# A change to a kernel

A Trainium2 kernel in raw Bass for eight cores. Each change is traced through the code before it is run; then its result is given, and at the end why.

## The inputs

From the reference program:

~~~python
kernel_name = 'mk_flamingo_gated_d2_seqx_r4_2a418d'
~~~

The reference program's inputs, by name, type and shape, before any split over the cores:

~~~text
x: float32 [8, 100, 256]
ctx_768: float32 [8, 361, 192]
mask_BxS2_bk0: bool [8, 361]
g_xattn: float32 [2]
g_ffn: float32 [2]
L0_xattn_Wq: float32 [256, 512]
L0_xattn_Wk: float32 [192, 512]
L0_xattn_Wv: float32 [192, 512]
L0_xattn_Wo: float32 [512, 256]
L0_xattn_bo: float32 [256]
L0_ffn_wf: float32 [256, 256]
L0_ffn_uf: float32 [256, 256]
L0_ffn_bf: float32 [256]
L0_ffn_wi: float32 [256, 256]
L0_ffn_ui: float32 [256, 256]
L0_ffn_bi: float32 [256]
L0_ffn_wc: float32 [256, 256]
L0_ffn_uc: float32 [256, 256]
L0_ffn_bc: float32 [256]
L0_ffn_wo: float32 [256, 256]
L0_ffn_uo: float32 [256, 256]
L0_ffn_bo: float32 [256]
L0_ffn_in_c: float32 [256]
L1_xattn_ln_x_g: float32 [192]
L1_xattn_ln_x_b: float32 [192]
L1_xattn_ln_l_g: float32 [256]
L1_xattn_ln_l_b: float32 [256]
L1_xattn_qn_g: float32 [64]
L1_xattn_kn_g: float32 [64]
L1_xattn_Wq: float32 [256, 256]
L1_xattn_Wkv: float32 [512, 192]
L1_xattn_Wlkv: float32 [512, 256]
L1_xattn_Wo: float32 [256, 256]
L1_xattn_bo: float32 [256]
L1_ffn_router_w: float32 [32, 256]
L1_ffn_router_bias: float32 [32]
L1_ffn_gate_w: float32 [32, 128, 256]
L1_ffn_up_w: float32 [32, 128, 256]
L1_ffn_down_w: float32 [32, 256, 128]
L1_ffn_sgate_w: float32 [512, 256]
L1_ffn_sup_w: float32 [512, 256]
L1_ffn_sdown_w: float32 [256, 512]
~~~

## The kernel

This version passes the check below. Parts that the changes do not touch are left out, as marked.

~~~python
import concourse.bass as bass
from concourse import mybir
from contextlib import ExitStack
NCORES = 8
NB = 8
S = 100
D = 256
KD = D // 128
C = 192
CR = C - 128
L = 361
LE = L + 1
LT = 3
LP = LT * 128
LR = L - 2 * 128
H0 = 8
H1 = 4
DH = 64
I0 = H0 * DH
I1 = H1 * DH
NK1 = LP + S
NE = 32
NSH = 4
GROUP = 4
NGROUPS = (NSH + NE) // GROUP
PART = GROUP * D
EARLY_GROUPS = 2
BIG = 1e30
HEADS0 = NB * H0
LNX_G, LNX_B, LNL_G, LNL_B, QN_G, KN_G, IN_C, BF, BI, BC = 0, 2, 4, 6, 8, 9, 10, 12, 14, 16
NCOLS = 18
WF_, WI_, WC_, OVER_CELL, WO_, UO_ = 0, 1, 2, 3, 6, 7
# ... lines 33 to 39 left out
        for n, (key, kind) in enumerate(seq):
# ... lines 41 to 48 left out
    def bank(self, key):
        return self.banks[self.at[key]]
    def done(self, key):
        return self.at[key] + 1
    def emptied(self, key):
        return self.count[key]
    def before(self, key):
        at = self.at[key]
        same = [n for n in range(at) if self.banks[n] is self.banks[at]]
        return self.left[same[-1]] if same else None
def build(nc, x, own, ctx, ctx_t, mask, rows, cols, w0, wo0, wffn, wlat, wctx, wo1, wrt, wmoe, ident_in, out):
    F = mybir.dt.float32
    R = mybir.dt.float32r
    BF16 = mybir.dt.bfloat16
    ALU = mybir.AluOpType
    ACT = mybir.ActivationFunctionType
    AX = mybir.AxisListType
    with ExitStack() as stack, ExitStack() as early, ExitStack() as late:
        def sb(name, shape, dt=F, where=stack):
            return where.enter_context(nc.sbuf_tensor(name, shape, dt))
        def sem(name):
            return stack.enter_context(nc.semaphore(name))
        ident = sb("ident", [128, 128])
        ROWS = 4 + NE
# ... lines 73 to 76 left out
        half_bias = sb("half_bias", [128, 4])
# ... lines 78 to 86 left out
        X = sb("X", [S, NB, D])
# ... lines 88 to 91 left out
        MV = sb("MV", [S, 4, NB, 2])
        RS = sb("RS", [S, 4, NB])
        P = sb("P", [S, 3, 512])
# ... lines 95 to 100 left out
        WF = sb("WF", [128, 8, KD, D])
        xT2 = sb("xT2", [128, 2, KD, S])
        xT2o = sb("xT2o", [128, KD, S])
        cell2 = sb("cell2", [128, 2, KD, S])
        gate_fi = sb("gate_fi", [128, 2 * KD, S])
# ... lines 106 to 116 left out
        mvc = sb("mvc", [128, LT, 2])
        rstdc = sb("rstdc", [128, LT])
        ssk = sb("ssk", [128, LT * H1])
        rk = sb("rk", [128, LT * H1])
        def chunks(ap, k):
            return ap.rearrange("p (k n) -> p k n", k=k)
# ... lines 123 to 125 left out
        def in_slot1(lo, n, k):
            return chunks(w_raw[1][:, lo:lo + n], k)
# ... lines 128 to 131 left out
        W0H = sb("W0H", [128, 3, KD, I0], R, early)
# ... lines 133 to 139 left out
        qT0 = [sb(n, [128, 2, 4, 2 * S], R, early) for n in ("qT0H", "qT0L")]
        kT0 = [sb(n, [128, 2, 4, LE], R, early) for n in ("kT0H", "kT0L")]
# ... lines 142 to 170 left out
        bank = [stack.enter_context(nc.psum_tensor(f"bank{i}", [128, 512], F)) for i in range(8)]
        def part(g, p):
            return w_raw[g][:, p * PART:(p + 1) * PART]
# ... lines 174 to 194 left out
         logd, lsub, lexp, w_done, gate_d, up_d, sild, hidd, downd, summed) = (sems[n] for n in names)
        ld_ct = [sem("ld_ct0"), sem("ld_ct1")]
        ld_we = [sem(f"ld_we{g}") for g in range(NGROUPS)]
        def beside0(b, h):
            n = b + 1
            table = {0: [("xt", n), ("k", n, 0)], 1: [("x1", b - 2), ("q", n, 0)], 2: [("ot", b - 1), ("k", n, 1)],
                     3: [("gf", b - 2), ("k", n, 2)], 4: [("wo", b - 1), ("gc", b - 2)], 5: [("q", n, 1), ("k", n, 3)],
                     6: [("v", n, 0), ("v", n, 1)], 7: [("v", n, 2)]}
            keys = [key for key in table[h] if 0 <= key[1] < NB and (key[0] not in ("xt", "q") or key[1] % 2 == 0)]
            if b in (2, 4, 6) and h in (1, 5, 7):
                keys.append(({2: "ct", 4: "kv", 6: "kt"}[b], (1, 5, 7).index(h)))
            return keys
        BEFORE0 = [("k", 0, 0), ("k", 0, 1), ("xt", 0), ("k", 0, 2), ("k", 0, 3), ("q", 0, 0), ("q", 0, 1), ("v", 0, 0)]
        FIRST0 = [("v", 0, 1), ("v", 0, 2)]
        AFTER0 = [("x1", NB - 2), ("ot", NB - 1), ("gf", NB - 2), ("wo", NB - 1), ("gc", NB - 2), ("x1", NB - 1), ("gf", NB - 1), ("gc", NB - 1)]
        def left_by(key):
            if key[0] == "v":
                return "dve" if key[2] == LT - 1 else "act"
            if key[0] in ("wo", "ct"):
                return "dve"
            return "act" if key[0] in ("x1", "gf", "gc", "kv", "kt") else "both"
        J1 = Jobs([bank[i] for i in (4, 5, 0, 1, 6, 7, 0, 1)], [bank[6], bank[0], bank[1]],
                  [(key, left_by(key)) for key in BEFORE0 + FIRST0 + [k for b in range(NB) for h in range(H0) for k in beside0(b, h)] + AFTER0])
        SBANK = [bank[2], bank[3]]
        AHEAD = len(SBANK)
        SB1 = [bank[2], bank[3], bank[0], bank[1]]
        PB1 = [bank[4], bank[5], bank[6], bank[7]]
        ZT, OT, YT = [bank[3], bank[0]], [bank[3], bank[4]], [bank[1], bank[3]]
        GATE, UP, DOWN = [bank[4], bank[5]], [bank[6], bank[7]], [bank[0], bank[1], bank[2], bank[3]]
        SUMS = 1 + NE
# ... lines 225 to 227 left out
            def load_ct(b):
                s = b % 2
                if b >= 2:
                    sp.wait_ge(ct_split, b - 1)
                sp.dma_start(cT[:, s, :, :], ctx_t[:, b, :].rearrange("(k p) n -> p k n", p=128)).then_inc(ld_ct[s], 16)
            def as_rows(w):
                return w.rearrange("(k p) n -> p k n", p=128)
            def load_group(g):
                sp.dma_start(w_raw[g][:, :], wmoe[g, :, :]).then_inc(ld_we[g], 16)
# ... lines 237 to 270 left out
        def _(pool):
            chain = [0]
            def own_result(ins):
                chain[0] += 1
                ins.then_inc(plink, 1)
                pool.wait_ge(plink, chain[0])
            def power(dst, src, width):
                return pool.tensor_tensor(dst, src, nhalf[0:dst.shape[0], 0:width], ALU.pow)
            pool.dma_start(rowb[:, 0:4], rows[0:4].partition_broadcast(128)).then_inc(ld_small, 16)
            pool.dma_start(bob[:, 0, :], rows[4:4 + D].partition_broadcast(S)).then_inc(ld_small, 16)
            pool.dma_start(colv[:, :], cols).then_inc(ld_small, 16)
            pool.dma_start(ownb[:, :], own).then_inc(ld_small, 16)
            pool.dma_start(bob[:, 1, :], rows[4 + 2 * D:4 + 3 * D].partition_broadcast(S)).then_inc(ld_small, 16)
# ... lines 284 to 289 left out
            def split_ct(b):
                s = b % 2
                pool.wait_ge(ld_ct[s], 16 * (b // 2 + 1))
                pool.wait_ge(ct_split, b)
                if b >= 2:
                    pool.wait_ge(j1, J1.done(("v", b - 2, LT - 1)))
                own_result(pool.tensor_tensor(cTs[0][:, s, :, :], cT[:, s, :, :], unit[:, 0:1].unsqueeze(2).broadcast_to([128, 2, LE]), ALU.mult))
                pool.tensor_tensor(cTs[1][:, s, :, :], cT[:, s, :, :], cTs[0][:, s, :, :].bitcast(F), ALU.subtract).then_inc(ct_split, 1)
            pool.wait_ge(init, 4)
            def power0(b):
                pool.wait_ge(st0, b + 1)
                power(RS[:, 0, b:b + 1], MV[:, 0, b, 1:2], 1).then_inc(rs0, 1)
            def power1(b):
                pool.wait_ge(st1, b + 1)
                power(RS[:, 1, b:b + 1], MV[:, 1, b, 1:2], 1).then_inc(rs1, 1)
            def choose(dst, src, b, done):
                width = src.shape[0]
                if b == 0:
                    pool.tensor_scalar(dst, src, ownb[0:width, 0:1], None, ALU.mult).then_inc(done, 1)
                else:
                    n = 1
# ... lines 311 to 319 left out
            def choose_x(b):
                pool.wait_ge(e1v, J1.emptied(("wo", b))[1])
                choose(Xo[:, :], X[:, b, :], b, own_x)
            def choose_t(b):
                pool.wait_ge(e1a, J1.emptied(("x1", b))[1])
                choose(xT2o[:, :, :], xT2[:, b % 2, :, :], b, own_t)
# ... lines 326 to 329 left out
            own_result(pool.tensor_tensor(Wkv0L[:, 1, :], src[:, 0, :], W0H[:, 1, 0, :].bitcast(F), ALU.subtract))
            pool.tensor_tensor(W0H[CR:128, 1, 1, :], src[CR:128, 1, :], W0H[CR:128, 1, 1, :].bitcast(F), ALU.subtract).then_inc(wv_split, 1)
            pool.wait_ge(wv_split, 1)
            split_ct(1)
# ... lines 334 to 341 left out
            pool.memset(maskb[:, LP:NK1], 0.0).then_inc(mask_set, 1)
            pool.tensor_scalar(maskb[:, 0:L], mask8[:, :], BIG, -BIG, ALU.mult, ALU.add).then_inc(mask_set, 1)
            for b in range(NB):
                if b + 2 < NB:
                    split_ct(b + 2)
                if b % 2 == 0 and b + 2 < NB:
                    power0(b + 2)
                    power0(b + 3)
                if b >= 2:
                    choose_t(b - 2)
                if b:
                    power1(b - 1)
                    choose_x(b - 1)
                if b == 1:
                    pool.wait_ge(cst, 1)
                    power(rstdc[:, :], mvc[:, :, 1], LT).then_inc(crs, 1)
                if b == 5:
                    pool.wait_ge(kss, 1)
                    own_result(power(rk[:, :], ssk[:, :], LT * H1))
                    view = kraw.rearrange("p t (h d) -> p t h d", d=DH)
                    for i in range(LT):
                        pool.tensor_tensor(view[:, i, :, :], view[:, i, :, :],
                                           rk[:, i * H1:(i + 1) * H1].unsqueeze(2).broadcast_to([128, H1, DH]), ALU.mult).then_inc(knd, 1)
            power1(NB - 1)
            choose_x(NB - 1)
            choose_t(NB - 2)
            choose_t(NB - 1)
            pool.wait_ge(st2, 1)
            power(RS[:, 2, 0:1], MV[:, 2, 0, 1:2], 1).then_inc(rs2, 1)
            pool.wait_ge(qss, 1)
            power(rq[:, :], ssq[:, :], 2 * H1).then_inc(rqd, 1)
            pool.wait_ge(st3, 1)
            power(RS[:, 3, 0:1], MV[:, 3, 0, 1:2], 1).then_inc(rs3, 1)
        @block.tensor
        def _(pe):
            E1 = {"act": e1a, "dve": e1v}
            def empty(key):
                before = J1.before(key)
                if before:
                    pe.wait_ge(E1[before[0]], before[1])
            def emptied(key):
                eng, n = J1.emptied(key)
                pe.wait_ge(E1[eng], n)
            def product(dst, w, v, start, stop):
                pe.matmul(dst, w[0], v[0], start=start, stop=False)
                pe.matmul(dst, w[0], v[1], start=False, stop=False)
                return pe.matmul(dst, w[1], v[0], start=False, stop=stop)
            def pt_wait(g):
                pe.wait_ge(pt_v if g % 2 else pt_a, g // 2 + 1)
            def turn(g):
                pe.wait_ge(expd, g + 1)
                if g >= 2:
                    pt_wait(g - 2)
                for i in range(LT):
                    m = pe.transpose(bank[4 + g % 2][:, i * S:(i + 1) * S], P[:, g % 3, i * 128:(i + 1) * 128], ident[0:S, 0:S])
                m.then_inc(ptd, 1)
            def values0(g):
                b, h = divmod(g, H0)
                if h == 0:
                    for i in range(LT):
                        emptied(("v", b, i))
                pt_wait(g)
                if h == 0 and b:
                    pe.wait_ge(normed, b)
                for i, k in enumerate((128, 128, LR)):
                    m = pe.matmul(bank[7][0:S, h * DH:(h + 1) * DH], PTs[0:k, g % 2, i * S:(i + 1) * S],
                                  v0[0:k, b % 2, i, h * DH:(h + 1) * DH], start=i == 0, stop=i == LT - 1)
                m.then_inc(pvd, 1)
            def score0(g):
                b, h = divmod(g, H0)
                o = DH * (h % 2)
                if h == 0:
                    emptied(("q", b - b % 2, 1))
                if h % 2 == 0:
                    emptied(("k", b, h // 2))
                if g >= AHEAD:
                    pe.wait_ge(expd, g + 1 - AHEAD)
                lo = b % 2 * S
                product(SBANK[g % AHEAD][0:S, 0:LE], [t[o:o + DH, b // 2 % 2, h // 2, lo:lo + S] for t in qT0],
                        [t[o:o + DH, b % 2, h // 2, :] for t in kT0], True, True).then_inc(scored, 1)
            def turn_rows(dst, src, n):
                for k in range(n):
                    m = pe.transpose(dst[:, k * S:(k + 1) * S], src[:, k * 128:(k + 1) * 128], ident[0:S, 0:S])
                return m
            def gates(dst, b, which):
                for i in range(len(which) * KD):
                    g, m0 = which[i // KD], i % KD * 128
                    part = dst[:, i * S:(i + 1) * S]
                    for k in range(KD):
                        pe.matmul(part, WF[:, g, k, m0:m0 + 128], xT2[:, b % 2, k, :], start=k == 0, stop=False)
                    for k in range(KD):
                        m = pe.matmul(part, WF[:, OVER_CELL + g, k, m0:m0 + 128], cell2[:, b % 2, k, :], start=False, stop=k == KD - 1)
                return m
            def beside(key):
                name, b = key[0:2]
# ... lines 437 to 448 left out
                elif name == "k":
# ... lines 450 to 454 left out
                    cH, cL = (t[:, b % 2, :, :] for t in cTs)
                    product(dst[:, 0:LE], [W0H[:, 0, 0, cols], Wkv0L[:, 0, cols]], [cH[:, 0, :], cL[:, 0, :]], True, False)
                    pe.matmul(dst[:, 0:LE], W0H[:, 0, 1, cols], cH[:, 1, :], start=False, stop=False)
                    m = pe.matmul(dst[:, 0:LE], W0H[0:CR, 0, 1, cols], cL[0:CR, 1, :], start=False, stop=True)
                elif name == "v":
                    i = key[2]
                    n = min(128, L - i * 128)
                    if b == 0:
                        pe.wait_ge(wv_split, 1)
                    cH, cL = (t[:, b % 2, :, i * 128:i * 128 + n] for t in cTs)
                    product(dst[0:n, :], [cH[:, 0, :], cL[:, 0, :]], [W0H[:, 1, 0, :], Wkv0L[:, 1, :]], True, False)
                    pe.matmul(dst[0:n, :], cH[:, 1, :], W0H[:, 1, 1, :], start=False, stop=False)
                    m = pe.matmul(dst[0:n, :], cL[0:CR, 1, :], W0H[0:CR, 1, 1, :], start=False, stop=True)
                elif name == "q":
                    if b == 0:
                        pe.wait_ge(wsplit0, 2)
# ... lines 471 to 485 left out
                elif name == "gf":
                    if b == 0:
                        pe.wait_ge(ld_wf, 16)
                    emptied(("x1", b))
                    pe.wait_ge(celld, b + 1)
                    m = gates(dst, b, (WF_, WI_))
                elif name == "gc":
                    m = gates(dst, b, (WC_,))
                elif name == "ct":
                    pe.wait_ge(cnd, 1)
                    for k, r in ((0, 128), (1, CR)):
# ... lines 497 to 503 left out
                elif name == "kt":
                    pe.wait_ge(knd, LT)
                    for k in range(KD):
                        m = pe.transpose(dst[:, k * 128:(k + 1) * 128], kraw[:, b, k * 128:(k + 1) * 128], ident[:, :])
                m.then_inc(j1, 1)
            def keep_busy(n):
                for i in range(n):
                    pe.matmul(bank[2][0:S, :], P[:, 0, 0:S], P[:, 1, :], start=True, stop=True)
            pe.wait_ge(zeroed, 1)
            keep_busy(4)
            for key in BEFORE0:
                beside(key)
            for g in range(AHEAD):
                score0(g)
            for key in FIRST0:
                beside(key)
            emptied(("k", 0, 1))
            emptied(("q", 0, 0))
            pe.wait_ge(init, 4)
            for g in range(HEADS0):
                turn(g)
                if g + AHEAD < HEADS0:
                    score0(g + AHEAD)
                for key in beside0(*divmod(g, H0)):
                    beside(key)
                if g:
                    values0(g - 1)
            values0(HEADS0 - 1)
            def keep_warm(n, free):
                for i in range(n):
                    pe.matmul(free[0:S, :], ident[:, 0:S], WF[:, 0, :, :], start=True, stop=True)
            for key in AFTER0:
                if key == ("x1", NB - 1):
                    keep_warm(2, bank[7])
                beside(key)
            pe.wait_ge(expd, HEADS0)
            hx = bank[2][0:S, 0:D]
            pe.matmul(hx, twos[:, :], bo_row[:, :], start=True, stop=False)
# ... lines 542 to 549 left out
            def turn_to(dsts, src):
                for k, dst in enumerate(dsts):
                    m = pe.transpose(dst[:, 0:S], src[:, k * 128:(k + 1) * 128], ident[0:S, 0:S])
                return m
# ... lines 554 to 607 left out
            def gate_up(g):
                pe.wait_ge(ld_we[g], 16)
                for p, (dst, ready, left) in enumerate(((GATE[g % 2], gate_d, sild), (UP[g % 2], up_d, hidd))):
                    w = part(g, p)
                    if g >= 2:
                        pe.wait_ge(left, g - 1)
                    for e in range(GROUP):
                        for k in range(KD):
                            at = (k * GROUP + e) * 128
                            m = pe.matmul(dst[:, e * S:(e + 1) * S], w[:, at:at + 128], yT[:, k, :], start=k == 0, stop=k == KD - 1)
                    m.then_inc(ready, 1)
            def down(g):
                w = part(g, 2)
                pe.wait_ge(hidd, g + 1)
                for e in range(GROUP):
                    if g:
                        pe.wait_ge(summed, 1 if g == 1 else 1 + (g - 2) * GROUP + e + 1)
                    dst = DOWN[e if g else 0]
                    m = pe.matmul(dst[0:S, 0:D], hid[:, g % 2, e * S:(e + 1) * S], w[:, e * D:(e + 1) * D],
                                  start=g > 0 or e == 0, stop=g > 0 or e == GROUP - 1)
                    if g or e == GROUP - 1:
                        m.then_inc(downd, 1)
# ... lines 630 to 638 left out
        def _(act):
            def job(key):
                act.wait_ge(j1, J1.done(key))
            def copy(dst, src, scale=1.0):
                return act.activation(dst, src, ACT.Copy, scale=scale)
            def high(dst, src):
                act.activation(dst, src, ACT.Copy).then_inc(whi, 1)
# ... lines 646 to 651 left out
            def exps(g):
                act.wait_ge(maxed, g + 1)
                if g >= 3:
                    act.wait_ge(ptd, g - 2)
                act.activation(P[:, g % 3, 0:L], SBANK[g % AHEAD][0:S, 0:L], ACT.Exp, bias=nmax[:, g:g + 1],
                               accum_out=esum[:, g:g + 1]).then_inc(expd, 1)
            def turned(g):
                act.wait_ge(ptd, g + 1)
                if g >= 2:
                    act.wait_ge(pvd, g - 1)
                copy(PTs[:, g % 2, 0:LT * S], bank[4 + g % 2][:, 0:LT * S]).then_inc(pt_a, 1)
            def beside(key):
                name, b = key[0:2]
                s = b % 2
                src = J1.bank(key)
                if left_by(key) == "dve":
                    return
                job(key)
                if name == "xt":
                    copy(xnT0[0][:, :, :], chunks(src[:, 0:4 * S], KD)).then_inc(h1, 1)
                elif name == "x1":
                    if b >= 2:
                        act.wait_ge(own_t, b - 1)
                    copy(xT2[:, s, :, :], chunks(src[:, 0:KD * S], KD), 2.0).then_inc(e1a, 1)
                elif name == "k":
                    if key[2] == 0 and b >= 2:
                        act.wait_ge(scored, H0 * (b - 1))
                    copy(kT0[0][:, s, key[2], :], src[:, 0:LE]).then_inc(h1, 1)
                elif name == "v":
                    if key[2] == 0 and b >= 2:
                        act.wait_ge(pvd, H0 * (b - 1))
                    copy(v0[:, s, key[2], :], src[:, :]).then_inc(e1a, 1)
                elif name == "q":
                    i = key[2] * 2
                    copy(qT0[0][:, b // 2 % 2, i:i + 2, :], chunks(src[:, 0:4 * S], 2), DH ** -0.5).then_inc(h1, 1)
                elif name == "ot":
                    copy(oTh[:, s, :, :], chunks(src[:, 0:4 * S], 4)).then_inc(h1, 1)
                elif name == "gf":
                    if b == 0:
                        act.wait_ge(biased, 1)
                    for i in range(2 * KD):
                        m = act.activation(gate_fi[:, i, :], src[:, i * S:(i + 1) * S], ACT.Tanh, bias=half_bias[:, i:i + 1], scale=0.25)
                    m.then_inc(e1a, 1)
                elif name == "gc":
                    for i in range(KD):
                        m = act.activation(gate_c[:, i, :], src[:, i * S:(i + 1) * S], ACT.Tanh, bias=colv[:, BC + i:BC + i + 1], scale=0.5)
                    m.then_inc(e1a, 1)
                elif name == "kv":
                    copy(kraw[:, b, :], src[:, 0:I1])
                    act.activation(ksq[:, b, :], src[:, 0:I1], ACT.Square)
                    copy(V1[:, b, :], src[:, I1:2 * I1]).then_inc(e1a, 1)
                elif name == "kt":
                    copy(kT1[:, :, b * 128:(b + 1) * 128], chunks(src[:, 0:D], KD)).then_inc(e1a, 1)
            for key in BEFORE0:
                if key == ("k", 0, 1):
                    act.wait_ge(ld_wq, 16)
                    high(W0H[:, 2, :, :], chunks(rawq, KD))
                beside(key)
            act.wait_ge(ld_small, 16 * 7)
            act.activation(gains[:, :], rowb[:, 0:4], ACT.Tanh).then_inc(tanh_g, 1)
            act.wait_ge(init, 4)
            for g in range(AHEAD):
                exps(g)
            for key in FIRST0:
                beside(key)
            for g in range(HEADS0):
                if g % 2 == 0:
                    turned(g)
                if g + AHEAD < HEADS0:
                    exps(g + AHEAD)
                for key in beside0(*divmod(g, H0)):
                    beside(key)
            for key in AFTER0:
                beside(key)
            act.wait_ge(hx_done, 1)
            act.activation(th[:, :], bank[2][0:S, 0:D], ACT.Tanh, scale=0.5).then_inc(thd, 1)
            act.wait_ge(ztd, 1)
            act.activation(zT[:, 1, :], ZT[1][:, 0:S], ACT.Identity, bias=colv[:, LNL_B + 1:LNL_B + 2],
                           scale=colv[:, LNL_G + 1:LNL_G + 2]).then_inc(zt_a, 1)
            act.wait_ge(qkd, 1)
            act.activation(sqs, bank[4][0:S, :], ACT.Square).then_inc(sqd, 1)
# ... lines 733 to 749 left out
            def gated(g):
                act.wait_ge(gate_d, g + 1)
                if g >= 2:
                    act.wait_ge(hidd, g - 1)
                act.activation(sil[:, g % 2, :], GATE[g % 2][:, 0:GROUP * S], ACT.Silu).then_inc(sild, 1)
# ... lines 755 to 757 left out
        def _(dve):
            chain = [0]
            def own_result(ins):
                chain[0] += 1
                ins.then_inc(link, 1)
                dve.wait_ge(link, chain[0])
            def job(key):
                dve.wait_ge(j1, J1.done(key))
            def stats(src, p, b, done):
                mv = MV[:, p, b, :]
                own_result(dve.bn_stats(bn[:, :], src))
                own_result(dve.bn_aggr(mv, bn[:, :]))
                if p == 2:
                    dve.tensor_scalar(mv[:, 1:2], mv[:, 1:2], 1.0 + 1e-5, 1e-10, ALU.mult, ALU.add).then_inc(done, 1)
                else:
                    dve.tensor_scalar(mv[:, 1:2], mv[:, 1:2], 1e-5, None, ALU.add).then_inc(done, 1)
            def standardise(dst, src, p, b):
                return dve.tensor_scalar(dst, src, MV[:, p, b, 0:1], RS[:, p, b:b + 1], ALU.subtract, ALU.mult)
            def low(key, dst, src, hi):
                dve.wait_ge(h1, J1.high[key])
                return dve.tensor_tensor(dst, src, hi.bitcast(F), ALU.subtract)
            def low_part(dst, src, hi, n, done):
                dve.wait_ge(whi, n)
                dve.tensor_tensor(dst, src, hi.bitcast(F), ALU.subtract).then_inc(done, 1)
# ... lines 782 to 787 left out
            def put_bias(b):
                dve.wait_ge(xn0, b + 1)
                own_result(dve.tensor_tensor(X[:, b, :], X[:, b, :], bob[:, 0, :], ALU.add))
            def maximum(g):
                dve.wait_ge(scored, g + 1)
                dve.tensor_reduce(nmax[:, g:g + 1], SBANK[g % AHEAD][0:S, 0:L], AX.X, ALU.max, negate=True).then_inc(maxed, 1)
            def turned(g):
                dve.wait_ge(ptd, g + 1)
                if g >= 2:
                    dve.wait_ge(pvd, g - 1)
                dve.tensor_copy(PTs[:, g % 2, 0:LT * S], bank[4 + g % 2][:, 0:LT * S]).then_inc(pt_v, 1)
            def normalise(b):
                g0 = b * H0
                dve.wait_ge(expd, g0 + H0)
                own_result(dve.reciprocal(esum[:, g0:g0 + H0], esum[:, g0:g0 + H0]))
                dve.wait_ge(pvd, g0 + H0)
                dve.tensor_tensor(osb[:, b % 2, :].rearrange("p (h d) -> p h d", d=DH), bank[7][0:S, :].rearrange("p (h d) -> p h d", d=DH),
                                  esum[:, g0:g0 + H0].unsqueeze(2).broadcast_to([S, H0, DH]), ALU.mult).then_inc(normed, 1)
            def beside(key):
                name, b = key[0:2]
                s = b % 2
                src = J1.bank(key)
                if left_by(key) == "act":
                    return
                if name == "xt":
                    low(key, xnT0[1][:, :, :], chunks(src[:, 0:4 * S], KD), xnT0[0][:, :, :]).then_inc(e1v, 1)
                elif name == "k":
                    c = key[2]
                    low(key, kT0[1][:, s, c, :], src[:, 0:LE], kT0[0][:, s, c, :]).then_inc(e1v, 1)
                elif name == "v":
                    job(key)
                    dve.tensor_copy(v0[0:LR, s, LT - 1, :], src[0:LR, :]).then_inc(e1v, 1)
                elif name == "q":
                    i = key[2] * 2
                    dve.wait_ge(h1, J1.high[key])
                    dve.scalar_tensor_tensor(out=qT0[1][:, b // 2 % 2, i:i + 2, :].rearrange("p k n -> p (k n)"), in0=src[:, 0:4 * S],
                                             scalar=DH ** -0.5, in1=qT0[0][:, b // 2 % 2, i:i + 2, :].bitcast(F).rearrange("p k n -> p (k n)"),
                                             op0=ALU.mult, op1=ALU.subtract).then_inc(e1v, 1)
                elif name == "ot":
                    low(key, oTl[:, s, :, :], chunks(src[:, 0:4 * S], 4), oTh[:, s, :, :]).then_inc(e1v, 1)
                elif name == "wo":
                    job(key)
                    dve.scalar_tensor_tensor(out=X[:, b, :], in0=src[0:S, 0:D], scalar=gains[0:S, 0:1], in1=X[:, b, :],
                                             op0=ALU.mult, op1=ALU.add).then_inc(e1v, 1)
                    dve.wait_ge(e1v, J1.emptied(key)[1])
                elif name == "ct":
                    job(key)
                    for k, r in ((0, 128), (1, CR)):
                        m = dve.tensor_scalar(cval[0:r, k, b * 128:(b + 1) * 128], src[0:r, k * 128:(k + 1) * 128],
                                              colv[0:r, LNX_G + k:LNX_G + k + 1], colv[0:r, LNX_B + k:LNX_B + k + 1], ALU.mult, ALU.add)
                    m.then_inc(e1v, 1)
            def new_cell(t):
                s = t % 2
                dve.wait_ge(e1a, J1.emptied(("gc", t))[1])
                dve.wait_ge(celld, t + 1)
                dve.scalar_tensor_tensor(out=kept[:, :, :], in0=gate_fi[:, 0:KD, :], scalar=1.0, in1=cell2[:, s, :, :], op0=ALU.add, op1=ALU.mult)
                own_result(dve.scalar_tensor_tensor(out=entered[:, :, :], in0=gate_fi[:, KD:2 * KD, :], scalar=1.0, in1=gate_c[:, :, :],
                                                    op0=ALU.add, op1=ALU.mult))
                dve.scalar_tensor_tensor(out=cell2[:, 1 - s, :, :], in0=kept[:, :, :], scalar=0.5, in1=entered[:, :, :],
                                         op0=ALU.mult, op1=ALU.add).then_inc(celld, 1)
            def x1_norm(b):
                dve.wait_ge(rs1, b + 1)
                standardise(XN1[:, b % 2, :], X[:, b, :], 1, b).then_inc(xn1, 1)
# ... lines 851 to 861 left out
                maximum(g)
            for key in FIRST0:
                beside(key)
            for g in range(HEADS0):
                b, h = divmod(g, H0)
                if h == 1 and b:
                    normalise(b - 1)
                if g % 2:
                    turned(g)
                if g + AHEAD < HEADS0:
                    maximum(g + AHEAD)
                if b == 0 and h == 0:
                    dve.wait_ge(tanh_g, 1)
                    dve.tensor_scalar(half_bias[:, :], colv[:, BF:BF + 4], 0.5, None, ALU.mult).then_inc(biased, 1)
                    dve.tensor_scalar(qk_gain[:, :], colv[:, QN_G:QN_G + 1], colv[:, KN_G:KN_G + 1], DH ** -0.5, ALU.mult, ALU.mult)
                    dve.tensor_scalar(cell2[:, 0, :, :], colv[:, IN_C:IN_C + KD].unsqueeze(2).broadcast_to([128, KD, S]), 2.0, None, ALU.mult).then_inc(celld, 1)
                    dve.tensor_scalar(bob[:, 1, :], bob[:, 1, :], gains[0:S, 1:2], None, ALU.mult)
                    own_result(dve.tensor_scalar(bob[:, 0, :], bob[:, 0, :], gains[0:S, 0:1], None, ALU.mult))
                if b == 0 and h in (3, 4):
                    put_bias(h - 3)
                if b == 0 and h == 6:
                    dve.wait_ge(ld_ctok, 16)
                    for i in range(LT):
                        m = dve.bn_stats(bnc[:, i, :], ctok[:, i, :])
                    own_result(m)
                    for i in range(LT):
                        m = dve.bn_aggr(mvc[:, i, :], bnc[:, i, :])
                    own_result(m)
                    dve.tensor_scalar(mvc[:, :, 1], mvc[:, :, 1], 1e-5, None, ALU.add).then_inc(cst, 1)
                if b == 2 and h == 0:
                    dve.wait_ge(crs, 1)
                    for i in range(LT):
                        m = dve.tensor_scalar(ctok[:, i, :], ctok[:, i, :], mvc[:, i, 0:1], rstdc[:, i:i + 1], ALU.subtract, ALU.mult)
                    m.then_inc(cnd, 1)
                if b == 5 and h == 0:
                    dve.wait_ge(e1a, J1.emptied(("kv", LT - 1))[1])
                    own_result(dve.tensor_reduce(ssk[:, :], ksq.rearrange("p t (h d) -> p t h d", d=DH), AX.X, ALU.add))
                    dve.tensor_scalar(ssk[:, :], ssk[:, :], 1.0 / DH, 1e-16, ALU.mult, ALU.max).then_inc(kss, 1)
                for key in beside0(b, h):
                    beside(key)
                if b % 2 == 0 and b + 2 < NB and h in (2, 3):
                    n = b + h
                    dve.wait_ge(ld_xrest, 16)
                    stats(X[:, n, :], 0, n, st0)
                if h == 5 and b:
                    stats(X[:, b - 1, :], 1, b - 1, st1)
                if b % 2 == 0 and b + 2 < NB and h in (4, 5):
                    n = b + h - 2
                    dve.wait_ge(rs0, n + 1)
                    standardise(XN0[:, n % 2, :], X[:, n, :], 0, n).then_inc(xn0, 1)
                    put_bias(n)
                if h == 6 and b >= 2:
                    new_cell(b - 2)
                if h == 7 and b:
                    x1_norm(b - 1)
            normalise(NB - 1)
            for key in AFTER0:
                if key == ("x1", NB - 1):
                    stats(X[:, NB - 1, :], 1, NB - 1, st1)
# ... lines 921 to 966 left out
            def hidden(g):
                dve.wait_ge(sild, g + 1)
                dve.wait_ge(up_d, g + 1)
                if g >= 2:
                    dve.wait_ge(downd, 1 + (g - 2) * GROUP)
                dve.tensor_tensor(hid[:, g % 2, :], UP[g % 2][:, 0:GROUP * S], sil[:, g % 2, :], ALU.mult).then_inc(hidd, 1)
            def add_shared():
                dve.wait_ge(downd, 1)
                dve.scalar_tensor_tensor(out=Xo[:, :], in0=DOWN[0][0:S, 0:D], scalar=gains[0:S, 3:4], in1=Xo[:, :],
                                         op0=ALU.mult, op1=ALU.add).then_inc(summed, 1)
            def add_expert(r):
                dve.wait_ge(downd, 1 + r + 1)
                dve.wait_ge(summed, 1 + r)
                dve.scalar_tensor_tensor(out=Xo[:, :], in0=DOWN[r % GROUP][0:S, 0:D], scalar=w_tok[:, r:r + 1], in1=Xo[:, :],
                                         op0=ALU.mult, op1=ALU.add).then_inc(summed, 1)
# ... lines 982 to 1008 left out
def kernel(**inputs):
# ... lines 1010 to 1013 left out
    def pad(v):
        return np.concatenate([v, np.zeros(128 * KD - v.shape[0], v.dtype)]).reshape(KD, 128)
    def twice(w):
        return np.concatenate([w, w[128:]])
    def by_group(w):
        return w.reshape(NGROUPS, GROUP, 128, KD, 128).transpose(0, 4, 3, 1, 2).reshape(NGROUPS, 128, PART)
# ... lines 1020 to 1023 left out
    cols = np.concatenate([pad(a["L1_xattn_ln_x_g"]), pad(a["L1_xattn_ln_x_b"]), pad(a["L1_xattn_ln_l_g"]), pad(a["L1_xattn_ln_l_b"]),
                           np.tile(a["L1_xattn_qn_g"], 2)[None], np.tile(a["L1_xattn_kn_g"], 2)[None], pad(a["L0_ffn_in_c"]),
# ... lines 1026 to 1049 left out
    aps = {k[3:]: nc.dram_tensor(k, v.shape, mybir.dt.from_np(v.dtype), kind="ExternalInput").ap() for k, v in feeds[0].items()}
    out = nc.dram_tensor("out_0", (S, D), mybir.dt.float32, kind="ExternalOutput").ap()
# ... lines 1052 to 1055 left out
~~~

## The check

Each version is built for the chip and then run in the instruction-level simulator with its race detector on. The run must end, and the outputs must be finite and agree with the reference within bounds. A version can fail by a data race, a semaphore race, a deadlock, NaN or inf, wrong values, a read of memory that it has not written, or a refusal by the build. The simulator fills memory that was never written with NaN and refuses most reads of bytes that still belong to an earlier tile.

## Change 1, to the kernel above

~~~diff
--- before.py
+++ after.py
@@ -195,26 +195,28 @@
          logd, lsub, lexp, w_done, gate_d, up_d, sild, hidd, downd, summed) = (sems[n] for n in names)
         ld_ct = [sem("ld_ct0"), sem("ld_ct1")]
         ld_we = [sem(f"ld_we{g}") for g in range(NGROUPS)]
-        def beside0(b, h):
+        def around0(p, place):
+            b, c = divmod(p, H0 // 2)
             n = b + 1
-            table = {0: [("xt", n), ("k", n, 0)], 1: [("x1", b - 2), ("q", n, 0)], 2: [("ot", b - 1), ("k", n, 1)],
-                     3: [("gf", b - 2), ("k", n, 2)], 4: [("wo", b - 1), ("gc", b - 2)], 5: [("q", n, 1), ("k", n, 3)],
-                     6: [("v", n, 0), ("v", n, 1)], 7: [("v", n, 2)]}
-            keys = [key for key in table[h] if 0 <= key[1] < NB and (key[0] not in ("xt", "q") or key[1] % 2 == 0)]
-            if b in (2, 4, 6) and h in (1, 5, 7):
-                keys.append(({2: "ct", 4: "kv", 6: "kt"}[b], (1, 5, 7).index(h)))
+            table = {(0, 0): [("v", b, 2), ("ot", b - 1)], (0, 1): [("k", b, 2), ("q", b, 1), ("gc", b - 2)],
+                     (1, 0): [("xt", n), ("wo", b - 1)], (1, 1): [("k", b, 3), ("k", n, 0)],
+                     (2, 0): [("v", n, 0), ("x1", b - 1)], (2, 1): [("q", n, 0), ("gf", b - 1)],
+                     (3, 0): [("k", n, 1)], (3, 1): [("v", n, 1), ("gi", b - 1)]}
+            keys = [key for key in table[c, place] if 0 <= key[1] < NB and (key[0] not in ("xt", "q") or key[1] % 2 == 0)]
+            if place == 1 and c and b in (1, 6):
+                keys.append(("ct" if b == 1 else "kv", c - 1))
             return keys
-        BEFORE0 = [("k", 0, 0), ("k", 0, 1), ("xt", 0), ("k", 0, 2), ("k", 0, 3), ("q", 0, 0), ("q", 0, 1), ("v", 0, 0)]
-        FIRST0 = [("v", 0, 1), ("v", 0, 2)]
-        AFTER0 = [("x1", NB - 2), ("ot", NB - 1), ("gf", NB - 2), ("wo", NB - 1), ("gc", NB - 2), ("x1", NB - 1), ("gf", NB - 1), ("gc", NB - 1)]
+        BEFORE0 = [("k", 0, 0), ("xt", 0), ("q", 0, 0)]
+        FIRST0 = [("k", 0, 1), ("v", 0, 0), ("v", 0, 1)]
+        AFTER0 = [("ot", NB - 1), ("gc", NB - 2), ("wo", NB - 1)] + [("kt", i) for i in range(LT)] + [(n, NB - 1) for n in ("x1", "gf", "gi", "gc")]
         def left_by(key):
             if key[0] == "v":
                 return "dve" if key[2] == LT - 1 else "act"
             if key[0] in ("wo", "ct"):
                 return "dve"
-            return "act" if key[0] in ("x1", "gf", "gc", "kv", "kt") else "both"
-        J1 = Jobs([bank[i] for i in (4, 5, 0, 1, 6, 7, 0, 1)], [bank[6], bank[0], bank[1]],
-                  [(key, left_by(key)) for key in BEFORE0 + FIRST0 + [k for b in range(NB) for h in range(H0) for k in beside0(b, h)] + AFTER0])
+            return "act" if key[0] in ("x1", "gf", "gi", "gc", "kv", "kt") else "both"
+        J1 = Jobs([bank[i] for i in (4, 5, 0, 1, 6)], [bank[1], bank[6], bank[0]],
+                  [(key, left_by(key)) for key in BEFORE0 + FIRST0 + [k for p in range(HEADS0 // 2) for i in range(2) for k in around0(p, i)] + AFTER0])
         SBANK = [bank[2], bank[3]]
         AHEAD = len(SBANK)
         SB1 = [bank[2], bank[3], bank[0], bank[1]]
@@ -292,7 +294,7 @@
                 pool.wait_ge(ld_ct[s], 16 * (b // 2 + 1))
                 pool.wait_ge(ct_split, b)
                 if b >= 2:
-                    pool.wait_ge(j1, J1.done(("v", b - 2, LT - 1)))
+                    pool.wait_ge(j1, J1.done(("k", b - 2, H0 // 2 - 1)))
                 own_result(pool.tensor_tensor(cTs[0][:, s, :, :], cT[:, s, :, :], unit[:, 0:1].unsqueeze(2).broadcast_to([128, 2, LE]), ALU.mult))
                 pool.tensor_tensor(cTs[1][:, s, :, :], cT[:, s, :, :], cTs[0][:, s, :, :].bitcast(F), ALU.subtract).then_inc(ct_split, 1)
             pool.wait_ge(init, 4)
@@ -342,20 +344,22 @@
             pool.memset(maskb[:, LP:NK1], 0.0).then_inc(mask_set, 1)
             pool.tensor_scalar(maskb[:, 0:L], mask8[:, :], BIG, -BIG, ALU.mult, ALU.add).then_inc(mask_set, 1)
             for b in range(NB):
+                ahead = b % 2 == 0 and b + 2 < NB
+                if ahead:
+                    power0(b + 2)
+                if b:
+                    power1(b - 1)
+                if ahead:
+                    power0(b + 3)
+                if b == 0:
+                    pool.wait_ge(cst, 1)
+                    power(rstdc[:, :], mvc[:, :, 1], LT).then_inc(crs, 1)
                 if b + 2 < NB:
                     split_ct(b + 2)
-                if b % 2 == 0 and b + 2 < NB:
-                    power0(b + 2)
-                    power0(b + 3)
-                if b >= 2:
-                    choose_t(b - 2)
                 if b:
-                    power1(b - 1)
                     choose_x(b - 1)
-                if b == 1:
-                    pool.wait_ge(cst, 1)
-                    power(rstdc[:, :], mvc[:, :, 1], LT).then_inc(crs, 1)
-                if b == 5:
+                    choose_t(b - 1)
+                if b == NB - 1:
                     pool.wait_ge(kss, 1)
                     own_result(power(rk[:, :], ssk[:, :], LT * H1))
                     view = kraw.rearrange("p t (h d) -> p t h d", d=DH)
@@ -364,7 +368,6 @@
                                            rk[:, i * H1:(i + 1) * H1].unsqueeze(2).broadcast_to([128, H1, DH]), ALU.mult).then_inc(knd, 1)
             power1(NB - 1)
             choose_x(NB - 1)
-            choose_t(NB - 2)
             choose_t(NB - 1)
             pool.wait_ge(st2, 1)
             power(RS[:, 2, 0:1], MV[:, 2, 0, 1:2], 1).then_inc(rs2, 1)
@@ -407,30 +410,33 @@
                     m = pe.matmul(bank[7][0:S, h * DH:(h + 1) * DH], PTs[0:k, g % 2, i * S:(i + 1) * S],
                                   v0[0:k, b % 2, i, h * DH:(h + 1) * DH], start=i == 0, stop=i == LT - 1)
                 m.then_inc(pvd, 1)
-            def score0(g):
-                b, h = divmod(g, H0)
-                o = DH * (h % 2)
-                if h == 0:
+            def score0(p):
+                b, c = divmod(p, H0 // 2)
+                if c == 0:
                     emptied(("q", b - b % 2, 1))
-                if h % 2 == 0:
-                    emptied(("k", b, h // 2))
-                if g >= AHEAD:
-                    pe.wait_ge(expd, g + 1 - AHEAD)
+                emptied(("k", b, c))
+                if p:
+                    pe.wait_ge(expd, 2 * p)
                 lo = b % 2 * S
-                product(SBANK[g % AHEAD][0:S, 0:LE], [t[o:o + DH, b // 2 % 2, h // 2, lo:lo + S] for t in qT0],
-                        [t[o:o + DH, b % 2, h // 2, :] for t in kT0], True, True).then_inc(scored, 1)
+                q = [t[:, b // 2 % 2, c, lo:lo + S] for t in qT0]
+                k = [t[:, b % 2, c, :] for t in kT0]
+                for n, (i, j) in enumerate(((0, 0), (0, 1), (1, 0))):
+                    for e in range(2):
+                        half = slice(e * DH, (e + 1) * DH)
+                        m = pe.matmul(SBANK[e][0:S, 0:LE], q[i][half], k[j][half], start=n == 0, stop=n == 2)
+                        if n == 2:
+                            m.then_inc(scored, 1)
             def turn_rows(dst, src, n):
                 for k in range(n):
                     m = pe.transpose(dst[:, k * S:(k + 1) * S], src[:, k * 128:(k + 1) * 128], ident[0:S, 0:S])
                 return m
-            def gates(dst, b, which):
-                for i in range(len(which) * KD):
-                    g, m0 = which[i // KD], i % KD * 128
+            def gates(dst, b, g):
+                for i in range(KD):
                     part = dst[:, i * S:(i + 1) * S]
                     for k in range(KD):
-                        pe.matmul(part, WF[:, g, k, m0:m0 + 128], xT2[:, b % 2, k, :], start=k == 0, stop=False)
+                        pe.matmul(part, WF[:, g, k, i * 128:(i + 1) * 128], xT2[:, b % 2, k, :], start=k == 0, stop=False)
                     for k in range(KD):
-                        m = pe.matmul(part, WF[:, OVER_CELL + g, k, m0:m0 + 128], cell2[:, b % 2, k, :], start=False, stop=k == KD - 1)
+                        m = pe.matmul(part, WF[:, OVER_CELL + g, k, i * 128:(i + 1) * 128], cell2[:, b % 2, k, :], start=False, stop=k == KD - 1)
                 return m
             def beside(key):
                 name, b = key[0:2]
@@ -455,7 +461,7 @@
                     cH, cL = (t[:, b % 2, :, :] for t in cTs)
                     product(dst[:, 0:LE], [W0H[:, 0, 0, cols], Wkv0L[:, 0, cols]], [cH[:, 0, :], cL[:, 0, :]], True, False)
                     pe.matmul(dst[:, 0:LE], W0H[:, 0, 1, cols], cH[:, 1, :], start=False, stop=False)
-                    m = pe.matmul(dst[:, 0:LE], W0H[0:CR, 0, 1, cols], cL[0:CR, 1, :], start=False, stop=True)
+                    m = pe.matmul(dst[:, 0:LE], W0H[:, 0, 1, cols], cL[:, 1, :], start=False, stop=True)
                 elif name == "v":
                     i = key[2]
                     n = min(128, L - i * 128)
@@ -464,7 +470,7 @@
                     cH, cL = (t[:, b % 2, :, i * 128:i * 128 + n] for t in cTs)
                     product(dst[0:n, :], [cH[:, 0, :], cL[:, 0, :]], [W0H[:, 1, 0, :], Wkv0L[:, 1, :]], True, False)
                     pe.matmul(dst[0:n, :], cH[:, 1, :], W0H[:, 1, 1, :], start=False, stop=False)
-                    m = pe.matmul(dst[0:n, :], cL[0:CR, 1, :], W0H[0:CR, 1, 1, :], start=False, stop=True)
+                    m = pe.matmul(dst[0:n, :], cL[:, 1, :], W0H[:, 1, 1, :], start=False, stop=True)
                 elif name == "q":
                     if b == 0:
                         pe.wait_ge(wsplit0, 2)
@@ -488,9 +494,11 @@
                         pe.wait_ge(ld_wf, 16)
                     emptied(("x1", b))
                     pe.wait_ge(celld, b + 1)
-                    m = gates(dst, b, (WF_, WI_))
+                    m = gates(dst, b, WF_)
+                elif name == "gi":
+                    m = gates(dst, b, WI_)
                 elif name == "gc":
-                    m = gates(dst, b, (WC_,))
+                    m = gates(dst, b, WC_)
                 elif name == "ct":
                     pe.wait_ge(cnd, 1)
                     for k, r in ((0, 128), (1, CR)):
@@ -513,22 +521,23 @@
             keep_busy(4)
             for key in BEFORE0:
                 beside(key)
-            for g in range(AHEAD):
-                score0(g)
+            score0(0)
             for key in FIRST0:
                 beside(key)
-            emptied(("k", 0, 1))
-            emptied(("q", 0, 0))
+            emptied(("k", 0, 0))
+            emptied(("xt", 0))
             pe.wait_ge(init, 4)
-            for g in range(HEADS0):
-                turn(g)
-                if g + AHEAD < HEADS0:
-                    score0(g + AHEAD)
-                for key in beside0(*divmod(g, H0)):
+            for p in range(HEADS0 // 2):
+                turn(2 * p)
+                turn(2 * p + 1)
+                for key in around0(p, 0):
                     beside(key)
-                if g:
-                    values0(g - 1)
-            values0(HEADS0 - 1)
+                if p + 1 < HEADS0 // 2:
+                    score0(p + 1)
+                values0(2 * p)
+                values0(2 * p + 1)
+                for key in around0(p, 1):
+                    beside(key)
             def keep_warm(n, free):
                 for i in range(n):
                     pe.matmul(free[0:S, :], ident[:, 0:S], WF[:, 0, :, :], start=True, stop=True)
@@ -689,8 +698,12 @@
                 elif name == "gf":
                     if b == 0:
                         act.wait_ge(biased, 1)
-                    for i in range(2 * KD):
+                    for i in range(KD):
                         m = act.activation(gate_fi[:, i, :], src[:, i * S:(i + 1) * S], ACT.Tanh, bias=half_bias[:, i:i + 1], scale=0.25)
+                    m.then_inc(e1a, 1)
+                elif name == "gi":
+                    for i in range(KD):
+                        m = act.activation(gate_fi[:, KD + i, :], src[:, i * S:(i + 1) * S], ACT.Tanh, bias=half_bias[:, KD + i:KD + i + 1], scale=0.25)
                     m.then_inc(e1a, 1)
                 elif name == "gc":
                     for i in range(KD):
@@ -703,7 +716,7 @@
                 elif name == "kt":
                     copy(kT1[:, :, b * 128:(b + 1) * 128], chunks(src[:, 0:D], KD)).then_inc(e1a, 1)
             for key in BEFORE0:
-                if key == ("k", 0, 1):
+                if key == ("xt", 0):
                     act.wait_ge(ld_wq, 16)
                     high(W0H[:, 2, :, :], chunks(rawq, KD))
                 beside(key)
@@ -714,12 +727,14 @@
                 exps(g)
             for key in FIRST0:
                 beside(key)
-            for g in range(HEADS0):
-                if g % 2 == 0:
-                    turned(g)
-                if g + AHEAD < HEADS0:
-                    exps(g + AHEAD)
-                for key in beside0(*divmod(g, H0)):
+            for p in range(HEADS0 // 2):
+                turned(2 * p)
+                for key in around0(p, 0):
+                    beside(key)
+                if p + 1 < HEADS0 // 2:
+                    exps(2 * p + 2)
+                    exps(2 * p + 3)
+                for key in around0(p, 1):
                     beside(key)
             for key in AFTER0:
                 beside(key)
@@ -862,24 +877,32 @@
                 maximum(g)
             for key in FIRST0:
                 beside(key)
-            for g in range(HEADS0):
-                b, h = divmod(g, H0)
-                if h == 1 and b:
-                    normalise(b - 1)
-                if g % 2:
-                    turned(g)
-                if g + AHEAD < HEADS0:
-                    maximum(g + AHEAD)
-                if b == 0 and h == 0:
+            for p in range(HEADS0 // 2):
+                b, c = divmod(p, H0 // 2)
+                ahead = b % 2 == 0 and b + 2 < NB
+                turned(2 * p + 1)
+                for key in around0(p, 0):
+                    beside(key)
+                if p + 1 < HEADS0 // 2:
+                    maximum(2 * p + 2)
+                    maximum(2 * p + 3)
+                if c == 3:
+                    normalise(b)
+                if c == 1 and b:
+                    stats(X[:, b - 1, :], 1, b - 1, st1)
+                for key in around0(p, 1):
+                    beside(key)
+                if c == 0 and b == 0:
                     dve.wait_ge(tanh_g, 1)
                     dve.tensor_scalar(half_bias[:, :], colv[:, BF:BF + 4], 0.5, None, ALU.mult).then_inc(biased, 1)
                     dve.tensor_scalar(qk_gain[:, :], colv[:, QN_G:QN_G + 1], colv[:, KN_G:KN_G + 1], DH ** -0.5, ALU.mult, ALU.mult)
                     dve.tensor_scalar(cell2[:, 0, :, :], colv[:, IN_C:IN_C + KD].unsqueeze(2).broadcast_to([128, KD, S]), 2.0, None, ALU.mult).then_inc(celld, 1)
                     dve.tensor_scalar(bob[:, 1, :], bob[:, 1, :], gains[0:S, 1:2], None, ALU.mult)
                     own_result(dve.tensor_scalar(bob[:, 0, :], bob[:, 0, :], gains[0:S, 0:1], None, ALU.mult))
-                if b == 0 and h in (3, 4):
-                    put_bias(h - 3)
-                if b == 0 and h == 6:
+                if c == 1 and b == 0:
+                    put_bias(0)
+                    put_bias(1)
+                if c == 2 and b == 0:
                     dve.wait_ge(ld_ctok, 16)
                     for i in range(LT):
                         m = dve.bn_stats(bnc[:, i, :], ctok[:, i, :])
@@ -888,33 +911,28 @@
                         m = dve.bn_aggr(mvc[:, i, :], bnc[:, i, :])
                     own_result(m)
                     dve.tensor_scalar(mvc[:, :, 1], mvc[:, :, 1], 1e-5, None, ALU.add).then_inc(cst, 1)
-                if b == 2 and h == 0:
+                if c == 0 and b == 1:
                     dve.wait_ge(crs, 1)
                     for i in range(LT):
                         m = dve.tensor_scalar(ctok[:, i, :], ctok[:, i, :], mvc[:, i, 0:1], rstdc[:, i:i + 1], ALU.subtract, ALU.mult)
                     m.then_inc(cnd, 1)
-                if b == 5 and h == 0:
+                if c == 0 and b == NB - 1:
                     dve.wait_ge(e1a, J1.emptied(("kv", LT - 1))[1])
                     own_result(dve.tensor_reduce(ssk[:, :], ksq.rearrange("p t (h d) -> p t h d", d=DH), AX.X, ALU.add))
                     dve.tensor_scalar(ssk[:, :], ssk[:, :], 1.0 / DH, 1e-16, ALU.mult, ALU.max).then_inc(kss, 1)
-                for key in beside0(b, h):
-                    beside(key)
-                if b % 2 == 0 and b + 2 < NB and h in (2, 3):
-                    n = b + h
+                if c == 1 and b >= 2:
+                    new_cell(b - 2)
+                if c < 2 and ahead:
+                    n = b + 2 + c
                     dve.wait_ge(ld_xrest, 16)
                     stats(X[:, n, :], 0, n, st0)
-                if h == 5 and b:
-                    stats(X[:, b - 1, :], 1, b - 1, st1)
-                if b % 2 == 0 and b + 2 < NB and h in (4, 5):
-                    n = b + h - 2
+                if c == 1 and b:
+                    x1_norm(b - 1)
+                if c >= 2 and ahead:
+                    n = b + c
                     dve.wait_ge(rs0, n + 1)
                     standardise(XN0[:, n % 2, :], X[:, n, :], 0, n).then_inc(xn0, 1)
                     put_bias(n)
-                if h == 6 and b >= 2:
-                    new_cell(b - 2)
-                if h == 7 and b:
-                    x1_norm(b - 1)
-            normalise(NB - 1)
             for key in AFTER0:
                 if key == ("x1", NB - 1):
                     stats(X[:, NB - 1, :], 1, NB - 1, st1)
~~~

### Trace

1. The diff, in its order.
 - Job tables: `beside0(b, h)` becomes `around0(p, place)`, per head pair. BEFORE0, FIRST0, AFTER0, a new "gi" job and J1's bank list (4, 5, 0, 1, 6, then 1, 6, 0) change.
 - Pool: `split_ct` waits on `("k", b - 2, 3)`; the order of power0, power1, choose_x, choose_t and the rstdc and rk work changes.
 - PE: `score0(p)` writes banks 2 and 3 for two heads at once; `gates` takes one gate; the last "k" and "v" matmuls contract over 128 rows instead of 64; the head loop steps by pairs.
 - ACT: "gf" and "gi" are separate; `high(W0H[:, 2...])` moves to before ("xt", 0); the loop steps by pairs.
 - DVE: the loop steps by pairs; normalise(b), stats, new_cell, x1_norm and put_bias move.

2. Job keys, first trips. Does each key occur once and for every batch?
 - p=0 place 0 gives `("v", 0, 2)`; place 1 gives `("k", 0, 2), ("q", 0, 1)`.
 - p=1 gives nothing at place 0 (xt 1 is odd, wo is -1), then `("k", 0, 3), ("k", 1, 0)`.
 - p=2 gives `("v", 1, 0)`; p=3 gives `("k", 1, 1)` and `("v", 1, 1)`.
 - Last batch b=7: x1 6, gf 6, gi 6 and gc 5 are in the loop; AFTER0 adds ot 7, gc 6, wo 7, kt 0 to 2, then x1, gf, gi, gc of 7.
 - "ct" is in batch 1 and "kv" in batch 6, indices 0 to 2.
 No key is missing or doubled.

3. Last reader of a cTs slot. For batch b the k and v jobs run from (b-1, c=1) to `("k", b, 3)` at (b, c=1, place 1); `("v", b, 2)` is at (b, c=0). `J1.done(("k", b - 2, H0 // 2 - 1))` is therefore the last one, and the new wait covers every read before `split_ct(b)` rewrites the slot.

4. The 128-row contraction. `cTs[1][:, s, :, :]` is written over all 128 partitions and both chunks by `split_ct`. `W0H[CR:128, 1, 1, :]` is written by Pool's subtract, which holds the low part of the weight in rows 64 to 127. The added product is low times low, a tiny term. The values stay right; the corresponding rows for key index 0 are written in left-out lines.

5. score0's two interleaved groups. Head e reads partitions 64e to 64e+63 and writes `SBANK[e]`, so each row tile keeps its own bank. The Trainium skill's PSUM page says that a first matmul clears written bits only in its own bank and quadrants; bank 2's group and bank 3's group do not clear one another. The order n=0,1,2 with start at 0 and stop at 2 is sound for each bank.

6. Waits at the head of `score0`, now for p=0. It runs, with b=0 and c=0:
 `if c == 0: emptied(("q", b - b % 2, 1))` and then `emptied(("k", b, c))`.
 So score0(0) waits for ("q", 0, 1) to be emptied. Where does PE produce that job? PE's order is:
 `for key in BEFORE0: beside(key)`, with `[("k", 0, 0), ("xt", 0), ("q", 0, 0)]`; then `score0(0)`; then FIRST0, `[("k", 0, 1), ("v", 0, 0), ("v", 0, 1)]`; then the p loop.
 ("q", 0, 1) stands in `(0, 1): [("k", b, 2), ("q", b, 1), ...]`, issued after turn(0), turn(1), score0(1) and values0(0), values0(1). It is behind score0(0) on the same queue. Before the change, BEFORE0 held both ("q", 0, 0) and ("q", 0, 1), so the wait could be met.

7. The number waited for. `left_by(("q", 0, 1))` is "both", and the DVE's q branch ends in `then_inc(e1v, 1)`. Jobs whose emptying counts on e1v, in J1's order: k00, xt0, q00, k01, v02, k02, q01, that is 1 to 7 (v00 and v01 count on e1a). `pe.wait_ge(E1[eng], n)` is thus e1v >= 7, if count is the running count as new_cell's `wait_ge(e1a, J1.emptied(("gc", t))[1])` uses it; part of `Jobs.__init__` is left out, yet any count that includes q01's own emptying gives the same.

8. Could another increment of e1v reach 7 first? PE has issued three J1 jobs at that point. The DVE can finish k00, xt0 and q00, giving e1v = 3 at most. It then comes to `maximum(g)` for g below AHEAD, where `dve.wait_ge(scored, g + 1)` needs scored >= 1. `scored` rises only in score0, at n == 2. Even past that, k01 would need PE's FIRST0. "wo" and "ct" jobs count on e1v, but PE issues none of them yet. So e1v stops at 3.

9. The other engines. ACT, after BEFORE0, runs `exps(0)`, which waits `maxed` >= 1, which is DVE's. DVE waits `scored` >= 1, which is PE's. PE waits e1v >= 7. The cycle is closed, and no schedule opens it, since every engine here is held in its own instruction stream by a semaphore wait.

10. Does it stand for later batches too? For b=2, score0(8) is issued in p=7 before around0(8, 1), where ("q", 2, 1) is; the same reversal. The heads of c=0 and c=1 read `qT0[:, ..., c, ...]` from ("q", b, 0), so the wait asks for the half that is first needed at c=2.

11. Remaining places.
 - The q weight split moves before ("xt", 0) on ACT; the DVE counterpart is in left-out lines 851 to 861, and is not guessed at.
 - v0's slot: ("v", n, 0) on ACT waits `pvd >= H0 * (n - 1)`, which covers batch n-2.
 - kT0's slot: ("k", n, 0) waits `scored >= H0 * (n - 1)`, and scored still rises by two per pair, eight per batch.
 - put_bias and the gate split show no access before the stall.
 
12. Could a race be met before the stall? Up to it PE runs `keep_busy` on bank 2 and three jobs on banks of the J1 list; the first five banks 4, 5, 0, 1, 6 are distinct from 2 and 3, and those jobs use 4, 5 and 0. Nothing else touches these before their j1 waits.

13. Weighing. Steps 6 to 9 give a hang that is certain on every schedule: PE sits before score0(0) on an emptying whose job it issues later. No earlier fault appeared in the printed lines. The forecast is a deadlock.

Verdict before the run: it deadlocks (chance of passing: 3 in 100).

### Result

The version deadlocked.

~~~text
DeadlockException: Deadlock detected!
simulate(): machine quiescent with 30 timeline(s) still parked — deadlock:
  core 0 I-137: parked on SemWait { wait: SyncWait { sync_type: semaphore, id: 123, ant_name: Some("st0"), wait_mode: sem_ge_imm, wait_value: Some(3), wait_reg: None }, receive_overhead_ns: 35 }
  core 0 I-2520: parked on SemWait { wait: SyncWait { sync_type: semaphore, id: 134, ant_name: Some("maxed"), wait_mode: sem_ge_imm, wait_value: Some(1), wait_reg: None }, receive_overhead_ns: 8 }
[cut]
~~~

## Trying a fix

Steps 6 to 10 found it. Of the printed lines, maxed >= 1 is ACT's wait in exps(0) and st0 >= 3 is Pool's in power0(2); both follow from PE waiting for ("q", 0, 1). The rest of the message is cut. Each q half must be awaited at the first score0 that reads it.

~~~diff
--- before.py
+++ after.py
@@ -413,6 +413,6 @@
             def score0(p):
                 b, c = divmod(p, H0 // 2)
-                if c == 0:
-                    emptied(("q", b - b % 2, 1))
+                if c % 2 == 0:
+                    emptied(("q", b - b % 2, c // 2))
                 emptied(("k", b, c))
                 if p:
~~~

score0(0) now needs e1v >= 3, which k00, xt0 and q00 supply. c=2 waits for ("q", b, 1), issued one pair before that score0, and c=3 follows it in PE order. ACT reaching exps(0) shows that q00 was produced, so the weight split before it is met. The printed later waits trace without a cycle, but the pair loop has never run past this point, and left-out lines after AFTER0 could hide a second fault. Chance of passing: 83 in 100.

The patched version passed the check.

The pass confirms that the halved wait lets the pair loop run to its end with no second fault reported; the patched version was not run on a chip. This cures the fault. Every read of `qT0` in `score0` still has a wait ahead of it for the half that fills its chunk. It keeps the whole paired schedule and moves no job of change 1 back.

## Why change 1 failed

A queue cannot pass a wait for a job that stands behind it on the same queue; the code's own issue order gives this rule. In the first kernel the same wait was safe because BEFORE0 held ("q", 0, 1) ahead of `score0`, and for later even batches `beside0` gave ("q", n, 1) at h = 5, ahead of the batch's first `score0`, issued at h = 6. The chunks c = 0 and 1 come from ("q", b, 0) for even b, so the first pairs never needed the later half. A chip would hang too (not run).

The trace in hindsight. The forecast was right, and by the true cause. Step 6 decided it, setting the wait for ("q", 0, 1) against PE's issue order.

Step 7's threshold of 7 recounts correctly, as does step 8's stop at 3. The threshold leans on the left-out `Jobs.__init__`, as do step 12's banks. Step 10's repeat at `score0(8)` also recounts, and the patched version removes that case too.

The pass shows, for the simulator only, that step 4's added low product stays within the bounds and that step 11's left-out weight split does not stop the run.

To carry over. When jobs are moved later in an engine's in-order stream, check each wait on that same engine that names a moved job: the job must be issued before the wait. Where only part of the data has been issued by then, the wait can name just that part if it is all that the next read needs; naming more is safe as long as that too is issued before the wait and the engine that empties it is not itself held by work behind the wait.
